# Start-up rework: W_sa^T loaded into borrowed esum and e_raw buffers, x staged from the first slot, and the start-up sums and dot products reordered

A Trainium2 kernel in raw Bass, reviewed for correctness before it was run.

## The reference

~~~python
import numpy as np
import jax
import jax.numpy as jnp
def _softmax(x, axis=-1):
    return jax.nn.softmax(x, axis=axis)
def _gelu(x):
    return jax.nn.gelu(x, approximate=True)
def _silu(x):
    return jax.nn.silu(x)
def _sigmoid(x):
    return jax.nn.sigmoid(x)
def _layernorm(x, axis=-1, eps=1e-5):
    m = jnp.mean(x, axis=axis, keepdims=True)
    v = jnp.var(x, axis=axis, keepdims=True)
    return (x - m) / jnp.sqrt(v + eps)
def _scatter_add(tgt, idx, src, axis=0):
    return tgt.at[idx].add(src)
def _segment_sum(src, seg, n):
    return jax.ops.segment_sum(src, seg, n)
kernel_name = 'mk_adj_resnorm_d1_adj_512_d124f0'
def setup_inputs(seed: int = 0):
    np.random.seed(seed)
    _w = jnp.asarray
    def _rec_inputs():
        import jax
        import jax.numpy as jnp
        _gk = jax.random.key(seed)
        x = -0.0005963 + 1.001 * jax.random.normal(jax.random.fold_in(_gk, 1), (3327, 512), jnp.float32)
        _w = (1.0 + jnp.arange(3327, dtype=jnp.float32)) ** -0.5
        _w = _w / _w.mean()
        _pij = jnp.clip(0.00480914 * _w[:, None] * _w[None, :], 0.0, 1.0)
        _a = jax.random.uniform(jax.random.fold_in(_gk, 2), (3327, 3327)) < _pij
        _af = _a.astype(jnp.float32)
        adj = _af
        return x, adj
    x, adj = _rec_inputs()
    def _L0_gnn_setup():
        import jax, jax.numpy as jnp
        import numpy as np
        N = 6144
        D_IN = 512
        D_OUT = 512
        DENSITY = 0.005
        key = jax.random.key(seed)
        ks = jax.random.split(key, 12)
        x = jax.random.normal(ks[0], (N, D_IN), dtype=jnp.float32)
        adj_a = (jax.random.uniform(ks[1], (N, N)) < DENSITY).astype(jnp.float32)
        adj_b = (jax.random.uniform(ks[2], (N, N)) < DENSITY).astype(jnp.float32)
        W_sa = jax.random.normal(ks[3], (D_IN, D_OUT), dtype=jnp.float32) * (1.414 / np.sqrt(D_IN + D_OUT))
        a_sa = jax.random.normal(ks[4], (1, 2 * D_OUT), dtype=jnp.float32) * (1.414 / np.sqrt(1 + 2 * D_OUT))
        stdv = 1.0 / np.sqrt(D_OUT)
        W_gcnb = jax.random.uniform(ks[5], (D_IN, D_OUT), minval=-stdv, maxval=stdv, dtype=jnp.float32)
        b_gcnb = jax.random.uniform(ks[6], (D_OUT,), minval=-stdv, maxval=stdv, dtype=jnp.float32)
        s = 1.0 / np.sqrt(2 * D_IN)
        Wa = jax.random.uniform(ks[7], (1, 2 * D_IN), minval=-s, maxval=s, dtype=jnp.float32)
        ba = jax.random.uniform(ks[8], (1,), minval=-s, maxval=s, dtype=jnp.float32)
        Wb = jax.random.uniform(ks[9], (1, 2 * D_IN), minval=-s, maxval=s, dtype=jnp.float32)
        bb = jax.random.uniform(ks[10], (1,), minval=-s, maxval=s, dtype=jnp.float32)
        return {'x': x, 'adj_a': adj_a, 'adj_b': adj_b, 'W_sa': W_sa, 'a_sa': a_sa, 'W_gcnb': W_gcnb, 'b_gcnb': b_gcnb, 'Wa': Wa, 'ba': ba, 'Wb': Wb, 'bb': bb}
    _L0_gnn_all = _L0_gnn_setup()
    _L0_gnn_in = {k: v for k, v in _L0_gnn_all.items() if k in ('W_sa', 'a_sa', 'W_gcnb', 'b_gcnb', 'Wa', 'ba', 'Wb', 'bb', )}
    del _L0_gnn_all
    return {
        "x": x,
        "adj": adj,
        "L0_gnn_W_sa": _L0_gnn_in["W_sa"],
        "L0_gnn_a_sa": _L0_gnn_in["a_sa"],
        "L0_gnn_W_gcnb": _L0_gnn_in["W_gcnb"],
        "L0_gnn_b_gcnb": _L0_gnn_in["b_gcnb"],
        "L0_gnn_Wa": _L0_gnn_in["Wa"],
        "L0_gnn_ba": _L0_gnn_in["ba"],
        "L0_gnn_Wb": _L0_gnn_in["Wb"],
        "L0_gnn_bb": _L0_gnn_in["bb"],
    }
def reference(x, adj, L0_gnn_W_sa, L0_gnn_a_sa, L0_gnn_W_gcnb, L0_gnn_b_gcnb, L0_gnn_Wa, L0_gnn_ba, L0_gnn_Wb, L0_gnn_bb):
    import jax
    import jax.numpy as jnp
    def _L0_gnn_ref(x, adj_a, adj_b, W_sa, a_sa, W_gcnb, b_gcnb, Wa, ba, Wb, bb):
        import jax, jax.numpy as jnp
        import numpy as np
        N = 6144
        D_IN = 512
        D_OUT = 512
        DENSITY = 0.005
        type_sum_a = adj_a @ x
        type_sum_b = adj_b @ x
        attn_a = jax.nn.sigmoid(jnp.concatenate([type_sum_a, x], axis=1) @ Wa.T + ba)
        attn_b = jax.nn.sigmoid(jnp.concatenate([type_sum_b, x], axis=1) @ Wb.T + bb)
        h = x @ W_sa
        Hd = h.shape[1]
        s_left = h @ a_sa[0, :Hd]
        s_right = h @ a_sa[0, Hd:]
        scores = s_left[:, None] + s_right[None, :]
        e = jnp.where(adj_a != 0, jnp.exp(-jax.nn.leaky_relu(scores, 0.01)), 0.0)
        attn = e / (jnp.sum(e, axis=1, keepdims=True) + 1e-05)
        x_a = attn @ h
        x_b = adj_b @ (x @ W_gcnb) + b_gcnb
        return jax.nn.sigmoid(attn_a * x_a + attn_b * x_b)
    x = _layernorm(x + _L0_gnn_ref(x, adj, adj, L0_gnn_W_sa, L0_gnn_a_sa, L0_gnn_W_gcnb, L0_gnn_b_gcnb, L0_gnn_Wa, L0_gnn_ba, L0_gnn_Wb, L0_gnn_bb), axis=-1)
    return x
_drawn_inputs = setup_inputs
def setup_inputs(seed=0):
    import zlib
    import numpy as np
    out = dict(_drawn_inputs(seed))
    spreads = {}
    factors = {'L0_gnn_a_sa': 3.283, 'L0_gnn_b_gcnb': 21.63, 'L0_gnn_Wa': 3.196}
    for name, (base, spread) in spreads.items():
        noise = np.random.default_rng([zlib.crc32(name.encode()), seed]).standard_normal(out[name].shape)
        drawn = base * np.exp(spread * noise) if base else spread * noise
        out[name] = jnp.asarray(drawn.astype(out[name].dtype))
    for name, factor in factors.items():
        out[name] = (out[name] * factor).astype(out[name].dtype)
    return out
~~~

## The kernel before

This version passed the check below.

~~~python
from contextlib import ExitStack
import concourse.bass as bass
from concourse import mybir
ALU = mybir.AluOpType
ACT = mybir.ActivationFunctionType
AX_X = mybir.AxisListType.X
F32 = mybir.dt.float32
F32R = mybir.dt.float32r
BF16 = mybir.dt.bfloat16
P = 128
SLOPE = 0.01
EPS_ATTN = 1e-5
EPS_NORM = 1e-5
RING = 3
E_RING = 2
STAGES = 4
def chunks_of(tiles):
    sizes = [5, 4, 4, 5, 4, 4]
    assert sum(sizes) == tiles and len(sizes) % RING == 0 and len(sizes) % E_RING == 0
    return [(sum(sizes[:c]), n) for c, n in enumerate(sizes)]
def groups_of(tiles):
    sizes = [3] * 8 + [2]
    assert sum(sizes) == tiles and 2 * len(sizes) % RING == 0
    return [(sum(sizes[:g]), n) for g, n in enumerate(sizes)]
def adj_resnorm_kernel(nc, x, adj_t, w_sa, w_sa_t, a_sa, w_gcnb, b_gcnb, wa, ba, wb, bb, out):
    TILES, _, D = x.shape
    KT = D // P
    CHUNKS = chunks_of(TILES)
    NC = len(CHUNKS)
    GROUPS = groups_of(TILES)
    EARLY = 2 * len(GROUPS)
    LAST = TILES - 1
    STAGED_X, STAGED_W = KT, KT + TILES
    assert TILES % 2 == 0
    with ExitStack() as ctx:
        def sb(name, shape, dt=F32):
            return ctx.enter_context(nc.sbuf_tensor(name, shape, dt))
        def psum(name, shape):
            return ctx.enter_context(nc.psum_tensor(name, shape, F32))
        def sem(name):
            return ctx.enter_context(nc.semaphore(name))
        x_hi = sb("x_hi", [P, TILES, D], F32R)
        x_lo = sb("x_lo", [P, TILES, D], F32R)
        w_hi = sb("w_hi", [P, 2, KT, D], F32R)
        w_lo = sb("w_lo", [P, 2, KT, D], F32R)
        width = [CHUNKS[s][1] for s in range(RING)]
        adj = [sb(f"adj{s}", [P, width[s], P]) for s in range(RING)]
        adj_r = [sb(f"adj_r{s}", [P, width[s], P], F32R) for s in range(RING)]
        e_hi = [sb(f"e_hi{s}", [P, width[s], P], F32R) for s in range(RING)]
        e_lo = [sb(f"e_lo{s}", [P, width[s], P], F32R) for s in range(RING)]
        e_raw = [sb(f"e_raw{s}", [P, max(width), P]) for s in range(E_RING)]
        esum = sb("esum", [P, 2, NC, P])
        zt_hi = sb("zt_hi", [P, 2, D], F32R)
        zt_lo = sb("zt_lo", [P, 2, D], F32R)
        work = sb("work", [P, STAGES, D])
        stage = [work[:, n, :] for n in range(STAGES)]
        zs = work[:, 0:2, :]
        y = [work[:, 2, :], work[:, 3, :]]
        x_row = sb("x_row", [P, D])
        product = sb("product", [P, D], BF16)
        v_l = sb("v_l", [P, D])
        v_r = sb("v_r", [P, D])[:, :]
        work_a = [v[:, :].rearrange("p (k m) -> p k m", k=KT) for v in (v_l, x_row)]
        w_gate = sb("w_gate", [P, 2, 2, D])
        bias_row = v_r
        ident = sb("ident", [P, P])
        ones = sb("ones", [P, P])
        diag = sb("diag", [P, P])
        l_row = sb("l_row", [P, 2, P])
        r_col = sb("r_col", [P, TILES])
        r_neg = sb("r_neg", [P, TILES])
        a_col = sb("a_col", [P, 2, KT])
        gate_bias = sb("gate_bias", [P, 2])
        row_cols = sb("row_cols", [P, 2, 3])
        held_cols = sb("held_cols", [P, 3])
        gate_z = sb("gate_z", [P, 2])
        denom = sb("denom", [P, 2, 4])
        gates = sb("gates", [P, 2, 2])
        inverse = sb("inverse", [P, 2])
        row_w = sb("row_w", [P, 2])
        alpha = sb("alpha", [P, 2])
        stats = sb("stats", [P, 2, 6])
        factor = sb("factor", [P, 8])
        scratch = sb("scratch", [P, 16])
        norm = sb("norm", [P, 2, 2])
        z1 = [psum(f"z1_{n}", [P, D]) for n in range(2)]
        z2 = [psum(f"z2_{n}", [P, D]) for n in range(2)]
        zt = [psum(f"zt_{n}", [P, D]) for n in range(2)]
        proj = psum("proj", [P, D])
        misc = psum("misc", [P, D])
        l_psum = misc[:, 0:P]
        den_psum = misc[:, P:P + 1]
        staged = [sem(f"staged{n}") for n in range(STAGES)]
        vectors = sem("vectors")
        a_loaded = sem("a_loaded")
        bias_loaded = sem("bias_loaded")
        adj_loaded = [sem(f"adj_loaded{s}") for s in range(RING)]
        stored = [sem(f"stored{n}") for n in range(2)]
        ident_zero, ident_ready = sem("ident_zero"), sem("ident_ready")
        ones_ready = sem("ones_ready")
        a_spread, v_summed, v_ready = sem("a_spread"), sem("v_summed"), sem("v_ready")
        w_hi_ready, w_lo_ready = sem("w_hi_ready"), sem("w_lo_ready")
        x_hi_ready, r_dot, r_ready, x_lo_ready = sem("x_hi_ready"), sem("r_dot"), sem("r_ready"), sem("x_lo_ready")
        bias_neg = sem("bias_neg")
        cols_held = sem("cols_held")
        row_joined, row_dots, diag_ready = sem("row_joined"), sem("row_dots"), sem("diag_ready")
        l_spread, l_ready = sem("l_spread"), sem("l_ready")
        relu_done, exp_done, adj_r_ready = sem("relu_done"), sem("exp_done"), sem("adj_r_ready")
        masked, e_hi_ready, e_lo_ready, esum_ready = sem("masked"), sem("e_hi_ready"), sem("e_lo_ready"), sem("esum_ready")
        adj_r_used, parts_used, den_ready = sem("adj_r_used"), sem("parts_used"), sem("den_ready")
        z_dots, gate_exp = sem("z_dots"), sem("gate_exp")
        gate_denoms, gates_ready = sem("gate_denoms"), sem("gates_ready")
        denoms, inverses, alpha_ready, zs_ready = sem("denoms"), sem("inverses"), sem("alpha_ready"), sem("zs_ready")
        zt_ready, zt_hi_ready, zt_lo_ready = sem("zt_ready"), sem("zt_hi_ready"), sem("zt_lo_ready")
        proj_ready, u_ready, tanh_ready = sem("proj_ready"), sem("u_ready"), sem("tanh_ready")
        y_steps, stats_ready = sem("y_steps"), sem("stats_ready")
        factor_ready, moment_steps, norm_ready, y_ready = (sem(n) for n in ("factor_ready", "moment_steps",
                                                                            "norm_ready", "y_ready"))
        block = ctx.enter_context(nc.Block())
        def since(eng, s, value):
            if not isinstance(value, int) or value > 0:
                eng.wait_ge(s, value)
        def for_tiles(eng, tile, start=0):
            for t in range(start, 2):
                tile(t, t)
            with eng.Fori(1, TILES // 2 - 1) as pair:
                tile(pair * 2, 0)
                tile(pair * 2 + 1, 1)
            tile(LAST - 1, 0)
        def piece(t, c):
            return t * NC + (EARLY + c + (NC if last(t) else 0))
        def copied(t, c):
            return t * NC + (EARLY - 2 * NC + c)
        def adj_landed(eng, base, c):
            eng.wait_ge(adj_loaded[c % RING], base + (c // RING + 1) * 16)
        def loads_before(t, again=True):
            return t * (NC // RING * 16) + (EARLY // RING + (NC // RING if last(t) and again else 0)) * 16
        def first(t):
            return isinstance(t, int) and t == 0
        def last(t):
            return isinstance(t, int) and t == LAST
        def has_older(t):
            return not isinstance(t, int) or t >= 2
        def x_rows(t):
            if isinstance(t, int):
                return x_hi[:, t, :].bitcast(F32), x_lo[:, t, :].bitcast(F32)
            return tuple(v[:, bass.ds(t, 1), :].rearrange("p o d -> p (o d)").bitcast(F32) for v in (x_hi, x_lo))
        @block.sync
        def _(sp):
            def load_stage(n):
                before = n - STAGES
                if 0 <= before < STAGED_X:
                    sp.wait_ge(v_summed, 2 * (before + 1))
                elif STAGED_X <= before < STAGED_W:
                    sp.wait_ge(x_lo_ready, before - STAGED_X + 1)
                elif before >= STAGED_W:
                    sp.wait_ge(w_lo_ready, before - STAGED_W + 1)
                if n < STAGED_X:
                    rows = w_sa_t[n]
                elif n < STAGED_W:
                    rows = x[n - STAGED_X]
                else:
                    rows = (w_sa, w_gcnb)[(n - STAGED_W) // KT][(n - STAGED_W) % KT]
                sp.dma_start(stage[n % STAGES], rows).then_inc(staged[n % STAGES], 16)
            def load_adj(t, c, copies, masks):
                j, n = CHUNKS[c]
                since(sp, adj_r_ready, copies)
                since(sp, masked, masks)
                sp.dma_start(adj[c % RING][:, :, :], adj_t[t, :, j:j + n, :]).then_inc(adj_loaded[c % RING], 16)
            def store(t, parity):
                sp.wait_ge(y_ready, t + 1)
                sp.dma_start(out[t], y[parity]).then_inc(stored[parity], 16)
            sp.dma_start(a_col[:, :, :], a_sa).then_inc(a_loaded, 16)
            for n in range(KT):
                load_stage(n)
            for n, w in enumerate((wa, wb)):
                sp.dma_start(w_gate[:, n, :, :].rearrange("p h d -> p (h d)"),
                             w.to_broadcast([P, 2 * D])).then_inc(vectors, 16)
            for n, b in enumerate((ba, bb)):
                sp.dma_start(gate_bias[:, n:n + 1], b.to_broadcast([P, 1])).then_inc(vectors, 16)
            for g, (j, n) in enumerate(GROUPS):
                for jt in range(j, j + n):
                    load_stage(STAGED_X + jt)
            def tile(t, parity):
                for c in range(NC):
                    if isinstance(t, int) and t < 2:
                        load_adj(t, c, EARLY, t * NC + (c - RING + 1))
                    else:
                        load_adj(t, c, 0, t * NC + (c - RING + 1))
                    if first(t):
                        for w in range(2 * KT * c // NC, 2 * KT * (c + 1) // NC):
                            load_stage(STAGED_W + w)
                if first(t):
                    sp.wait_ge(x_lo_ready, TILES)
                    sp.dma_start(bias_row, b_gcnb.to_broadcast([P, D])).then_inc(bias_loaded, 16)
                if has_older(t):
                    store(t - 2, parity)
            for_tiles(sp, tile)
            for c in range(NC):
                load_adj(LAST, c, copied(LAST, c) - (RING - 1), LAST * NC + min(c - RING + 1, 0))
            for c in range(NC):
                load_adj(LAST, c, copied(LAST, NC), LAST * NC + (c - RING + 1))
            store(LAST - 2, 1)
            store(LAST - 1, 0)
            store(LAST, 1)
            for n in range(2):
                sp.wait_ge(stored[n], 16 * TILES // 2)
        @block.gpsimd
        def _(pool):
            nc.gpsimd.memset(ident[:, :], 0.0).then_inc(ident_zero, 1)
            pool.wait_ge(ident_zero, 1)
            nc.gpsimd.affine_select(out=ident[:, :], in_=ident[:, :], compare_op=ALU.not_equal, fill=1.0, base=0,
                                    pattern=[[-1, P]], channel_multiplier=1).then_inc(ident_ready, 1)
            nc.gpsimd.memset(ones[:, :], 1.0).then_inc(ones_ready, 1)
            for n, value in enumerate((0.5, 1.0 / D, 0.25, EPS_NORM, -0.5, 1.5, 1.0)):
                nc.gpsimd.memset(factor[:, n:n + 1], value).then_inc(factor_ready, 1)
            pool.wait_ge(factor_ready, 7)
            def split_w(k, m):
                n = STAGED_W + m * KT + k
                pool.wait_ge(staged[n % STAGES], 16 * (n // STAGES + 1))
                pool.wait_ge(w_hi_ready, m * KT + k + 1)
                nc.gpsimd.tensor_tensor(w_lo[:, m, k, :], stage[n % STAGES], w_hi[:, m, k, :].bitcast(F32),
                                        ALU.subtract).then_inc(w_lo_ready, 1)
            for m in range(2):
                for k in range(KT):
                    split_w(k, m)
            def moments(t, parity):
                s, m = stats[:, parity, :], scratch
                pool.wait_ge(stats_ready, t + 1)
                steps = [
                    (m[:, 0:2], s[:, 1:3], s[:, 4:6], ALU.add),
                    (m[:, 2:3], s[:, 1:2], s[:, 4:5], ALU.subtract),
                    (m[:, 3:4], m[:, 2:3], m[:, 2:3], ALU.mult),
                    (m[:, 4:6], m[:, 0:2], factor[:, 0:2], ALU.mult),
                    (m[:, 6:7], m[:, 3:4], factor[:, 2:3], ALU.mult),
                    (m[:, 7:8], m[:, 5:6], m[:, 6:7], ALU.add),
                    (m[:, 8:9], m[:, 7:8], factor[:, 3:4], ALU.add),
                    (m[:, 9:10], m[:, 8:9], factor[:, 4:5], ALU.pow),
                    (m[:, 10:11], m[:, 9:10], m[:, 9:10], ALU.mult),
                    (m[:, 11:12], m[:, 10:11], m[:, 8:9], ALU.mult),
                    (m[:, 12:13], m[:, 11:12], factor[:, 4:5], ALU.mult),
                    (m[:, 13:14], m[:, 12:13], factor[:, 5:6], ALU.add),
                    (norm[:, parity, 1:2], m[:, 13:14], m[:, 9:10], ALU.mult),
                    (norm[:, parity, 0:1], m[:, 4:5], factor[:, 6:7], ALU.mult),
                ]
                for n, (dst, a, b, op) in enumerate(steps):
                    if n:
                        pool.wait_ge(moment_steps, t * (len(steps) - 1) + n)
                    ins = nc.gpsimd.tensor_tensor(dst, a, b, op)
                    ins.then_inc(moment_steps if n < len(steps) - 1 else norm_ready, 1)
            for_tiles(pool, moments)
            moments(LAST, 1)
        @block.scalar
        def _(act):
            def w_part(k, m):
                n = STAGED_W + m * KT + k
                act.wait_ge(staged[n % STAGES], 16 * (n // STAGES + 1))
                nc.scalar.copy(w_hi[:, m, k, :], stage[n % STAGES]).then_inc(w_hi_ready, 1)
            def x_part(jt):
                n = STAGED_X + jt
                act.wait_ge(staged[n % STAGES], 16 * (n // STAGES + 1))
                nc.scalar.copy(x_hi[:, jt, :], stage[n % STAGES]).then_inc(x_hi_ready, 1)
            def weights(t, parity, c):
                j, n = CHUNKS[c]
                e = e_raw[c % E_RING]
                if c == 0:
                    act.wait_ge(l_ready, t + 1)
                if first(t):
                    act.wait_ge(r_ready, j + n)
                since(act, esum_ready, t * NC + (c - E_RING + 1))
                for k in range(n):
                    ins = nc.scalar.activation(e[:, k, :], l_row[:, parity, :], ACT.Relu,
                                                bias=r_col[:, j + k:j + k + 1])
                ins.then_inc(relu_done, 1)
                act.wait_ge(relu_done, t * NC + (c + 1))
                for k in range(n):
                    ins = nc.scalar.activation(e[:, k, :], e[:, k, :], ACT.Exp, scale=SLOPE - 1.0,
                                                bias=r_neg[:, j + k:j + k + 1])
                ins.then_inc(exp_done, 1)
            def adjacency(t, c):
                adj_landed(act, loads_before(t, again=False), c)
                act.wait_ge(adj_r_used, copied(t, c) - (RING - 1))
                nc.scalar.copy(adj_r[c % RING][:, :, :], adj[c % RING][:, :, :]).then_inc(adj_r_ready, 1)
            def load_early(number):
                g, t = number // 2, number % 2
                j, n = GROUPS[g]
                since(act, adj_r_ready, number - RING + 1)
                act.dma_start(adj[number % RING][:, 0:n, :], adj_t[t, :, j:j + n, :]) \
                    .then_inc(adj_loaded[number % RING], 16)
            def adjacency_early(number):
                n = GROUPS[number // 2][1]
                if number + RING - 1 < EARLY:
                    load_early(number + RING - 1)
                act.wait_ge(adj_loaded[number % RING], (number // RING + 1) * 16)
                since(act, adj_r_used, number - RING + 1)
                nc.scalar.copy(adj_r[number % RING][:, 0:n, :], adj[number % RING][:, 0:n, :]) \
                    .then_inc(adj_r_ready, 1)
            def gate_exps(t, parity):
                act.wait_ge(z_dots, t * 2 + 2)
                act.wait_ge(cols_held, t + 1)
                for g in range(2):
                    nc.scalar.activation(denom[:, parity, g:g + 1], gate_z[:, g:g + 1], ACT.Exp, scale=-1.0,
                                         bias=held_cols[:, g:g + 1])
                nc.scalar.activation(row_w[:, parity:parity + 1], held_cols[:, 2:3], ACT.Exp,
                                     scale=-SLOPE).then_inc(gate_exp, 1)
            def zt_part(t, h):
                act.wait_ge(zt_ready, t * 2 + (2 - h))
                since(act, proj_ready, t * 2 - h)
                nc.scalar.copy(zt_hi[:, h, :], zt[h][:, :]).then_inc(zt_hi_ready, 1)
            def tanh_half(t, parity):
                act.wait_ge(u_ready, t + 1)
                nc.scalar.activation(y[parity], y[parity], ACT.Tanh, scale=0.5).then_inc(tanh_ready, 1)
            for number in range(RING - 1):
                load_early(number)
            act.wait_ge(v_summed, 2 * KT - 1)
            nc.scalar.copy(v_r, zt[1][:, :]).then_inc(v_ready, 1)
            for jt in range(GROUPS[0][1]):
                x_part(jt)
            for g in range(len(GROUPS)):
                if g + 1 < len(GROUPS):
                    for jt in range(GROUPS[g + 1][0], sum(GROUPS[g + 1])):
                        x_part(jt)
                for t in range(2):
                    adjacency_early(2 * g + t)
                if g == 0:
                    act.wait_ge(v_summed, 2 * KT)
                    nc.scalar.copy(v_l[:, :], zt[0][:, :]).then_inc(v_ready, 1)
                if g == 7:
                    weights(0, 0, 0)
                    weights(0, 0, 1)
            def tile(t, parity):
                for c in range(NC):
                    if not (first(t) and c < 2):
                        weights(t, parity, c)
                    if has_older(t):
                        adjacency(t, c)
                    if first(t):
                        for w in range(2 * KT * c // NC, 2 * KT * (c + 1) // NC):
                            w_part(w % KT, w // KT)
                    if c == 3 and not first(t):
                        gate_exps(t - 1, 1 - parity)
                        if has_older(t):
                            tanh_half(t - 2, parity)
                    if c == 5 and not first(t):
                        zt_part(t - 1, 1)
                        zt_part(t - 1, 0)
            for_tiles(act, tile)
            for c in range(NC):
                adjacency(LAST, c)
                if c < 2:
                    weights(LAST, 1, c)
                if c == 2:
                    gate_exps(LAST - 1, 0)
                    tanh_half(LAST - 2, 1)
            zt_part(LAST - 1, 1)
            zt_part(LAST - 1, 0)
            weights(LAST, 1, 2)
            weights(LAST, 1, 3)
            gate_exps(LAST, 1)
            weights(LAST, 1, 4)
            tanh_half(LAST - 1, 0)
            weights(LAST, 1, 5)
            zt_part(LAST, 1)
            zt_part(LAST, 0)
            tanh_half(LAST, 1)
        @block.tensor
        def _(pe):
            def sum_v():
                pe.wait_ge(a_spread, 2 * KT)
                for k in range(KT):
                    pe.wait_ge(staged[k], 16)
                    for h in (1, 0):
                        nc.tensor.matmul(zt[h][:, :], work_a[h][:, k, :], stage[k], start=(k == 0),
                                         stop=(k == KT - 1)).then_inc(v_summed, 1)
            def spread_l(t):
                pe.wait_ge(diag_ready, t + 1)
                nc.tensor.matmul(l_psum, ones[:, :], diag[:, :], start=True, stop=True).then_inc(l_spread, 1)
            def sum_z2(buffer, parity, j, n):
                for k in range(n):
                    jt = j + k
                    nc.tensor.matmul(z2[parity][:, :], buffer[:, k, :], x_hi[:, jt, :], start=(jt == 0), stop=False)
                    ins = nc.tensor.matmul(z2[parity][:, :], buffer[:, k, :], x_lo[:, jt, :], start=False,
                                           stop=(jt == TILES - 1))
                ins.then_inc(adj_r_used, 1)
            def early(g, t):
                j, n = GROUPS[g]
                number = 2 * g + t
                pe.wait_ge(adj_r_ready, number + 1)
                pe.wait_ge(x_lo_ready, j + n)
                sum_z2(adj_r[number % RING], t, j, n)
            def chunk_z2(t, parity, c):
                pe.wait_ge(adj_r_ready, copied(t, c) + 1)
                if c == 0:
                    pe.wait_ge(zs_ready, t * 2 - 2)
                sum_z2(adj_r[c % RING], parity, *CHUNKS[c])
            def chunk_z1(t, parity, c):
                j, n = CHUNKS[c]
                s = c % RING
                pe.wait_ge(e_lo_ready, t * NC + (c + 1))
                for k in range(n):
                    jt = j + k
                    nc.tensor.matmul(z1[parity][:, :], e_hi[s][:, k, :], x_hi[:, jt, :], start=(jt == 0), stop=False)
                    nc.tensor.matmul(z1[parity][:, :], e_hi[s][:, k, :], x_lo[:, jt, :], start=False, stop=False)
                    ins = nc.tensor.matmul(z1[parity][:, :], e_lo[s][:, k, :], x_hi[:, jt, :], start=False,
                                           stop=(jt == TILES - 1))
                ins.then_inc(parts_used, 1)
            def denominator(t, parity):
                pe.wait_ge(esum_ready, t * NC + NC)
                pe.wait_ge(l_ready, TILES if last(t) else t + 2)
                since(pe, denoms, t)
                for c in range(NC):
                    ins = nc.tensor.matmul(den_psum, esum[:, parity, c, :], ones[:, 0:1], start=(c == 0),
                                            stop=(c == NC - 1))
                ins.then_inc(den_ready, 1)
            def turn(t, h):
                pe.wait_ge(zs_ready, t * 2 + (2 - h))
                since(pe, zt_lo_ready, t * 2 - h)
                for k in range(KT):
                    ins = nc.tensor.transpose(zt[h][:, k * P:(k + 1) * P], zs[:, h, k * P:(k + 1) * P], ident[:, :])
                ins.then_inc(zt_ready, 1)
            def project(t, h):
                pe.wait_ge(zt_lo_ready, t * 2 + (2 - h))
                if h == 1:
                    if first(t):
                        pe.wait_ge(w_lo_ready, 2 * KT)
                    since(pe, u_ready, t)
                for k in range(KT):
                    for a, b in ((zt_hi, w_hi), (zt_hi, w_lo), (zt_lo, w_hi)):
                        ins = nc.tensor.matmul(proj[:, :], a[:, h, k * P:(k + 1) * P], b[:, h, k, :],
                                               start=(h == 1 and k == 0 and a is zt_hi and b is w_hi),
                                               stop=(h == 0 and k == KT - 1 and a is zt_lo))
                ins.then_inc(proj_ready, 1)
            sum_v()
            for g in range(len(GROUPS)):
                for t in range(2):
                    early(g, t)
                if g == 6:
                    spread_l(0)
            def tile(t, parity):
                for c in range(NC):
                    if has_older(t):
                        chunk_z2(t, parity, c)
                    chunk_z1(t, parity, c)
                    if c == 0:
                        since(pe, denoms, t - 1)
                        spread_l(t + 1)
                    if c == 2 and not first(t):
                        turn(t - 1, 1)
                        turn(t - 1, 0)
                    if c == 4 and not first(t):
                        project(t - 1, 1)
                        project(t - 1, 0)
                denominator(t, parity)
            for_tiles(pe, tile)
            for c in range(NC):
                chunk_z2(LAST, 1, c)
                if c == 2:
                    turn(LAST - 1, 1)
                    turn(LAST - 1, 0)
            chunk_z1(LAST, 1, 0)
            project(LAST - 1, 1)
            project(LAST - 1, 0)
            for c in range(1, NC):
                chunk_z1(LAST, 1, c)
                if c == 4:
                    turn(LAST, 1)
            denominator(LAST, 1)
            project(LAST, 1)
            turn(LAST, 0)
            project(LAST, 0)
        @block.vector
        def _(dve):
            def dot(in0, in1, scale, start, accum, done, count):
                since(dve, done, count)
                nc.vector.tensor_tensor_reduce(product[:, :], in0, in1, scale, start, ALU.mult, ALU.add,
                                               accum).then_inc(done, 1)
            dve.wait_ge(a_loaded, 16)
            dve.wait_ge(ones_ready, 1)
            for h in (1, 0):
                for k in range(KT):
                    nc.vector.tensor_scalar(work_a[h][:, k, :], ones[:, :], a_col[:, h, k:k + 1], None, ALU.mult) \
                        .then_inc(a_spread, 1)
            dve.wait_ge(vectors, 16 * 4)
            nc.vector.tensor_scalar(gate_bias[:, :], gate_bias[:, :], -1.0, None, ALU.mult).then_inc(bias_neg, 1)
            dve.wait_ge(bias_neg, 1)
            dve.wait_ge(v_ready, 1)
            def sources(g):
                j, n = GROUPS[g]
                for jt in range(j, j + n):
                    item = STAGED_X + jt
                    dve.wait_ge(staged[item % STAGES], 16 * (item // STAGES + 1))
                    dot(stage[item % STAGES], v_r, 1.0, 0.0, r_col[:, jt:jt + 1], r_dot, jt)
                    dve.wait_ge(x_hi_ready, jt + 1)
                    nc.vector.tensor_tensor(x_lo[:, jt, :], stage[item % STAGES], x_hi[:, jt, :].bitcast(F32),
                                            ALU.subtract).then_inc(x_lo_ready, 1)
                dve.wait_ge(r_dot, j + n)
                nc.vector.tensor_scalar(r_neg[:, j:j + n], r_col[:, j:j + n], -SLOPE, None, ALU.mult) \
                    .then_inc(r_ready, n)
            def target(t, parity):
                hi, lo = x_rows(t)
                nc.vector.tensor_tensor(x_row[:, :], hi, lo, ALU.add).then_inc(row_joined, 1)
                dve.wait_ge(row_joined, t + 1)
                dot(x_row[:, :], v_l[:, :], 1.0, 0.0, row_cols[:, parity, 2:3], row_dots, t * 3)
                for g in range(2):
                    dot(x_row[:, :], w_gate[:, g, 1, :], -1.0, gate_bias[:, g:g + 1], row_cols[:, parity, g:g + 1],
                        row_dots, t * 3 + (g + 1))
                since(dve, l_spread, t)
                dve.wait_ge(row_dots, t * 3 + 3)
                nc.vector.tensor_scalar(diag[:, :], ident[:, :], row_cols[:, parity, 2:3], None, ALU.mult) \
                    .then_inc(diag_ready, 1)
            def hold_cols(t, parity):
                nc.vector.tensor_copy(held_cols[:, :], row_cols[:, parity, :]).then_inc(cols_held, 1)
            def l_copy(t, parity):
                dve.wait_ge(l_spread, t + 1)
                nc.vector.tensor_copy(l_row[:, parity, :], l_psum).then_inc(l_ready, 1)
            def parts(t, parity, c):
                n = CHUNKS[c][1]
                s = c % RING
                e = e_raw[c % E_RING][:, 0:n, :]
                count = t * NC + (c + 1)
                dve.wait_ge(exp_done, count)
                adj_landed(dve, loads_before(t), c)
                if has_older(t) and not last(t):
                    dve.wait_ge(adj_r_ready, copied(t, c) + 1)
                nc.vector.scalar_tensor_tensor(e, adj[s][:, :, :], 0.0, e, ALU.not_equal, ALU.mult) \
                    .then_inc(masked, 1)
                dve.wait_ge(masked, count)
                since(dve, parts_used, t * NC + (c - RING + 1))
                nc.vector.tensor_copy(e_hi[s][:, :, :], e).then_inc(e_hi_ready, 1)
                dve.wait_ge(e_hi_ready, count)
                nc.vector.tensor_tensor(e_lo[s][:, :, :], e, e_hi[s][:, :, :].bitcast(F32), ALU.subtract) \
                    .then_inc(e_lo_ready, 1)
                if c == 0:
                    since(dve, den_ready, t - 1)
                nc.vector.tensor_reduce(esum[:, parity, c, :], e.rearrange("p j i -> p i j"), AX_X, ALU.add) \
                    .then_inc(esum_ready, 1)
            def gate_dots(t, parity):
                if last(t):
                    dve.wait_ge(adj_r_used, copied(LAST, NC))
                else:
                    dve.wait_ge(parts_used, t * NC + NC)
                for g in range(2):
                    dot(z2[parity][:, :], w_gate[:, g, 0, :], 1.0, 0.0, gate_z[:, g:g + 1], z_dots, t * 2 + g)
            def scale_z2(t, parity):
                dve.wait_ge(gate_exp, t + 1)
                nc.vector.tensor_scalar(denom[:, parity, 0:2], denom[:, parity, 0:2], 1.0, None, ALU.add) \
                    .then_inc(gate_denoms, 1)
                dve.wait_ge(gate_denoms, t + 1)
                nc.vector.reciprocal(gates[:, parity, :], denom[:, parity, 0:2]).then_inc(gates_ready, 1)
                dve.wait_ge(gates_ready, t + 1)
                if first(t):
                    dve.wait_ge(w_lo_ready, 2 * KT)
                    dve.wait_ge(bias_loaded, 16)
                since(dve, zt_ready, t * 2)
                nc.vector.tensor_scalar(zs[:, 1, :], z2[parity][:, :], gates[:, parity, 1:2], None, ALU.mult) \
                    .then_inc(zs_ready, 1)
            def scale_z1(t, parity):
                dve.wait_ge(den_ready, t + 1)
                nc.vector.tensor_scalar(denom[:, parity, 2:3], den_psum, row_w[:, parity:parity + 1], EPS_ATTN,
                                        ALU.mult, ALU.add).then_inc(denoms, 1)
                dve.wait_ge(denoms, t + 1)
                nc.vector.reciprocal(inverse[:, parity:parity + 1], denom[:, parity, 2:3]).then_inc(inverses, 1)
                dve.wait_ge(inverses, t + 1)
                nc.vector.scalar_tensor_tensor(alpha[:, parity:parity + 1], gates[:, parity, 0:1],
                                               row_w[:, parity:parity + 1], inverse[:, parity:parity + 1], ALU.mult,
                                               ALU.mult).then_inc(alpha_ready, 1)
                dve.wait_ge(alpha_ready, t + 1)
                nc.vector.tensor_scalar(zs[:, 0, :], z1[parity][:, :], alpha[:, parity:parity + 1], None, ALU.mult) \
                    .then_inc(zs_ready, 1)
            def zt_rest(t, h):
                dve.wait_ge(zt_hi_ready, t * 2 + (2 - h))
                since(dve, proj_ready, t * 2 - h)
                nc.vector.tensor_tensor(zt_lo[:, h, :], zt[h][:, :], zt_hi[:, h, :].bitcast(F32),
                                        ALU.subtract).then_inc(zt_lo_ready, 1)
            def add_bias(t, parity):
                dve.wait_ge(proj_ready, t * 2 + 2)
                if has_older(t):
                    dve.wait_ge(stored[parity], (t - parity) * 8)
                nc.vector.scalar_tensor_tensor(y[parity], bias_row, gates[:, parity, 1:2], proj[:, :],
                                               ALU.mult, ALU.add).then_inc(u_ready, 1)
            def residual(t, parity):
                hi, lo = x_rows(t)
                dve.wait_ge(tanh_ready, t + 1)
                nc.vector.scalar_tensor_tensor(y[parity], y[parity], 0.5, lo, ALU.mult, ALU.add).then_inc(y_steps, 1)
                dve.wait_ge(y_steps, t * 2 + 1)
                nc.vector.scalar_tensor_tensor(y[parity], y[parity], 0.5, hi, ALU.add, ALU.add).then_inc(y_steps, 1)
                dve.wait_ge(y_steps, t * 2 + 2)
                nc.vector.bn_stats(stats[:, parity, :], y[parity]).then_inc(stats_ready, 1)
            def normalise(t, parity):
                dve.wait_ge(norm_ready, t + 1)
                nc.vector.tensor_scalar(y[parity], y[parity], norm[:, parity, 0:1], norm[:, parity, 1:2],
                                        ALU.subtract, ALU.mult).then_inc(y_ready, 1)
            for g in range(len(GROUPS)):
                sources(g)
                if g == 2:
                    dve.wait_ge(v_ready, 2)
                    dve.wait_ge(x_lo_ready, GROUPS[0][1])
                    target(0, 0)
                if g == 7:
                    l_copy(0, 0)
            def tile(t, parity):
                for c in range(NC):
                    parts(t, parity, c)
                    if c == 0:
                        if not first(t):
                            hold_cols(t - 1, 1 - parity)
                            dve.wait_ge(cols_held, t)
                        target(t + 1, 1 - parity)
                    if c == 2:
                        if has_older(t):
                            add_bias(t - 2, parity)
                        if not first(t):
                            gate_dots(t - 1, 1 - parity)
                    if c == 3:
                        l_copy(t + 1, 1 - parity)
                        if not first(t):
                            scale_z2(t - 1, 1 - parity)
                            scale_z1(t - 1, 1 - parity)
                    if c == 4 and has_older(t):
                        residual(t - 2, parity)
                    if c == 5:
                        if not first(t):
                            zt_rest(t - 1, 1)
                            zt_rest(t - 1, 0)
                        if has_older(t):
                            normalise(t - 2, parity)
            for_tiles(dve, tile)
            add_bias(LAST - 2, 1)
            hold_cols(LAST - 1, 0)
            gate_dots(LAST - 1, 0)
            scale_z2(LAST - 1, 0)
            scale_z1(LAST - 1, 0)
            dve.wait_ge(gate_exp, LAST)
            hold_cols(LAST, 1)
            residual(LAST - 2, 1)
            zt_rest(LAST - 1, 1)
            zt_rest(LAST - 1, 0)
            for c in range(3):
                parts(LAST, 1, c)
            normalise(LAST - 2, 1)
            parts(LAST, 1, 3)
            gate_dots(LAST, 1)
            parts(LAST, 1, 4)
            scale_z2(LAST, 1)
            add_bias(LAST - 1, 0)
            parts(LAST, 1, 5)
            residual(LAST - 1, 0)
            zt_rest(LAST, 1)
            normalise(LAST - 1, 0)
            scale_z1(LAST, 1)
            zt_rest(LAST, 0)
            add_bias(LAST, 1)
            residual(LAST, 1)
            normalise(LAST, 1)
def kernel(x, adj, L0_gnn_W_sa, L0_gnn_a_sa, L0_gnn_W_gcnb, L0_gnn_b_gcnb, L0_gnn_Wa, L0_gnn_ba, L0_gnn_Wb,
           L0_gnn_bb):
    import numpy as np
    import concourse.bacc as bacc
    from concourse.bass_utils import run_bass_kernel_spmd
    x = np.asarray(x)
    adj = np.asarray(adj)
    nodes, d = x.shape
    tiles = -(-nodes // P)
    x_pad = np.zeros((tiles * P, d), x.dtype)
    x_pad[:nodes] = x
    adj_pad = np.zeros((tiles * P, tiles * P), adj.dtype)
    adj_pad[:nodes, :nodes] = adj
    adj_t = adj_pad.reshape(tiles, P, tiles, P).transpose(0, 3, 2, 1)
    arrays = {
        "x": x_pad.reshape(tiles, P, d),
        "adj_t": adj_t,
        "w_sa": np.asarray(L0_gnn_W_sa).reshape(d // P, P, d),
        "w_sa_t": np.asarray(L0_gnn_W_sa).T.reshape(d // P, P, d),
        "a_sa": np.asarray(L0_gnn_a_sa).reshape(2, d // P, P).transpose(2, 0, 1),
        "w_gcnb": np.asarray(L0_gnn_W_gcnb).reshape(d // P, P, d),
        "b_gcnb": np.asarray(L0_gnn_b_gcnb).reshape(1, d),
        "wa": np.asarray(L0_gnn_Wa),
        "ba": np.asarray(L0_gnn_ba).reshape(1, 1),
        "wb": np.asarray(L0_gnn_Wb),
        "bb": np.asarray(L0_gnn_bb).reshape(1, 1),
    }
    arrays = {f"{name}_dram": np.ascontiguousarray(a) for name, a in arrays.items()}
    nc = bacc.Bacc("TRN2", target_bir_lowering=False, num_devices=1)
    args = [nc.dram_tensor(name, a.shape, mybir.dt.from_np(a.dtype), kind="ExternalInput").ap()
            for name, a in arrays.items()]
    out = nc.dram_tensor("out_dram", (tiles, P, d), F32, kind="ExternalOutput").ap()
    adj_resnorm_kernel(nc, *args, out)
    r = run_bass_kernel_spmd(nc, [arrays], core_ids=[0])
    return np.asarray(r.results[0]["out_dram"]).reshape(tiles * P, d)[:nodes]
~~~

## The change

The change takes the four blocks of transposed `W_sa` out of the four-slot staging ring, so that tiles of `x` can be fetched and split from the very start. The blocks go into `esum`, which stays idle until the main loop, and `e_raw[1]`, which stays idle until `g == 7`, and each block has its own semaphore. TensorE now finishes `v_r` before `v_l` and starts as soon as each operand piece is ready. The first group's `x_lo` splits run before the dots that need `v_r`, so they overlap with the weight sums.

~~~diff
--- before.py
+++ after.py
@@ -29,9 +29,9 @@
     NC = len(CHUNKS)
     GROUPS = groups_of(TILES)
     EARLY = 2 * len(GROUPS)
     LAST = TILES - 1
-    STAGED_X, STAGED_W = KT, KT + TILES
+    STAGED_W = TILES
     assert TILES % 2 == 0
     with ExitStack() as ctx:
         def sb(name, shape, dt=F32):
             return ctx.enter_context(nc.sbuf_tensor(name, shape, dt))
@@ -57,8 +57,10 @@
         zs = work[:, 0:2, :]
         y = [work[:, 2, :], work[:, 3, :]]
         x_row = sb("x_row", [P, D])
         product = sb("product", [P, D], BF16)
+        w_t = [esum[:, :, :, :].rearrange("p t c i -> p (t c i)")[:, k * D:(k + 1) * D] for k in range(3)]
+        w_t.append(e_raw[1][:, 0:KT, :].rearrange("p k i -> p (k i)"))
         v_l = sb("v_l", [P, D])
         v_r = sb("v_r", [P, D])[:, :]
         work_a = [v[:, :].rearrange("p (k m) -> p k m", k=KT) for v in (v_l, x_row)]
         w_gate = sb("w_gate", [P, 2, 2, D])
@@ -92,8 +94,9 @@
         den_psum = misc[:, P:P + 1]
         staged = [sem(f"staged{n}") for n in range(STAGES)]
         vectors = sem("vectors")
         a_loaded = sem("a_loaded")
+        w_t_loaded = [sem(f"w_t_loaded{k}") for k in range(KT)]
         bias_loaded = sem("bias_loaded")
         adj_loaded = [sem(f"adj_loaded{s}") for s in range(RING)]
         stored = [sem(f"stored{n}") for n in range(2)]
         ident_zero, ident_ready = sem("ident_zero"), sem("ident_ready")
@@ -148,18 +151,15 @@
         @block.sync
         def _(sp):
             def load_stage(n):
                 before = n - STAGES
-                if 0 <= before < STAGED_X:
-                    sp.wait_ge(v_summed, 2 * (before + 1))
-                elif STAGED_X <= before < STAGED_W:
-                    sp.wait_ge(x_lo_ready, before - STAGED_X + 1)
+                if 0 <= before < STAGED_W:
+                    sp.wait_ge(x_lo_ready, before + 1)
+                    sp.wait_ge(r_dot, before + 1)
                 elif before >= STAGED_W:
                     sp.wait_ge(w_lo_ready, before - STAGED_W + 1)
-                if n < STAGED_X:
-                    rows = w_sa_t[n]
-                elif n < STAGED_W:
-                    rows = x[n - STAGED_X]
+                if n < STAGED_W:
+                    rows = x[n]
                 else:
                     rows = (w_sa, w_gcnb)[(n - STAGED_W) // KT][(n - STAGED_W) % KT]
                 sp.dma_start(stage[n % STAGES], rows).then_inc(staged[n % STAGES], 16)
             def load_adj(t, c, copies, masks):
@@ -170,18 +170,19 @@
             def store(t, parity):
                 sp.wait_ge(y_ready, t + 1)
                 sp.dma_start(out[t], y[parity]).then_inc(stored[parity], 16)
             sp.dma_start(a_col[:, :, :], a_sa).then_inc(a_loaded, 16)
-            for n in range(KT):
+            for k in range(KT):
+                sp.dma_start(w_t[k], w_sa_t[k]).then_inc(w_t_loaded[k], 16)
+            for n in range(STAGES):
                 load_stage(n)
             for n, w in enumerate((wa, wb)):
                 sp.dma_start(w_gate[:, n, :, :].rearrange("p h d -> p (h d)"),
                              w.to_broadcast([P, 2 * D])).then_inc(vectors, 16)
             for n, b in enumerate((ba, bb)):
                 sp.dma_start(gate_bias[:, n:n + 1], b.to_broadcast([P, 1])).then_inc(vectors, 16)
-            for g, (j, n) in enumerate(GROUPS):
-                for jt in range(j, j + n):
-                    load_stage(STAGED_X + jt)
+            for n in range(STAGES, TILES):
+                load_stage(n)
             def tile(t, parity):
                 for c in range(NC):
                     if isinstance(t, int) and t < 2:
                         load_adj(t, c, EARLY, t * NC + (c - RING + 1))
@@ -256,9 +257,9 @@
                 n = STAGED_W + m * KT + k
                 act.wait_ge(staged[n % STAGES], 16 * (n // STAGES + 1))
                 nc.scalar.copy(w_hi[:, m, k, :], stage[n % STAGES]).then_inc(w_hi_ready, 1)
             def x_part(jt):
-                n = STAGED_X + jt
+                n = jt
                 act.wait_ge(staged[n % STAGES], 16 * (n // STAGES + 1))
                 nc.scalar.copy(x_hi[:, jt, :], stage[n % STAGES]).then_inc(x_hi_ready, 1)
             def weights(t, parity, c):
                 j, n = CHUNKS[c]
@@ -311,12 +312,12 @@
                 act.wait_ge(u_ready, t + 1)
                 nc.scalar.activation(y[parity], y[parity], ACT.Tanh, scale=0.5).then_inc(tanh_ready, 1)
             for number in range(RING - 1):
                 load_early(number)
-            act.wait_ge(v_summed, 2 * KT - 1)
-            nc.scalar.copy(v_r, zt[1][:, :]).then_inc(v_ready, 1)
             for jt in range(GROUPS[0][1]):
                 x_part(jt)
+            act.wait_ge(v_summed, KT)
+            nc.scalar.copy(v_r, zt[1][:, :]).then_inc(v_ready, 1)
             for g in range(len(GROUPS)):
                 if g + 1 < len(GROUPS):
                     for jt in range(GROUPS[g + 1][0], sum(GROUPS[g + 1])):
                         x_part(jt)
@@ -365,13 +366,13 @@
             tanh_half(LAST, 1)
         @block.tensor
         def _(pe):
             def sum_v():
-                pe.wait_ge(a_spread, 2 * KT)
-                for k in range(KT):
-                    pe.wait_ge(staged[k], 16)
-                    for h in (1, 0):
-                        nc.tensor.matmul(zt[h][:, :], work_a[h][:, k, :], stage[k], start=(k == 0),
+                for h in (1, 0):
+                    for k in range(KT):
+                        pe.wait_ge(a_spread, (1 - h) * KT + k + 1)
+                        pe.wait_ge(w_t_loaded[k], 16)
+                        nc.tensor.matmul(zt[h][:, :], work_a[h][:, k, :], w_t[k], start=(k == 0),
                                          stop=(k == KT - 1)).then_inc(v_summed, 1)
             def spread_l(t):
                 pe.wait_ge(diag_ready, t + 1)
                 nc.tensor.matmul(l_psum, ones[:, :], diag[:, :], start=True, stop=True).then_inc(l_spread, 1)
@@ -482,18 +483,22 @@
                         .then_inc(a_spread, 1)
             dve.wait_ge(vectors, 16 * 4)
             nc.vector.tensor_scalar(gate_bias[:, :], gate_bias[:, :], -1.0, None, ALU.mult).then_inc(bias_neg, 1)
             dve.wait_ge(bias_neg, 1)
-            dve.wait_ge(v_ready, 1)
             def sources(g):
                 j, n = GROUPS[g]
                 for jt in range(j, j + n):
-                    item = STAGED_X + jt
+                    item = jt
                     dve.wait_ge(staged[item % STAGES], 16 * (item // STAGES + 1))
-                    dot(stage[item % STAGES], v_r, 1.0, 0.0, r_col[:, jt:jt + 1], r_dot, jt)
+                    if g > 0:
+                        dot(stage[item % STAGES], v_r, 1.0, 0.0, r_col[:, jt:jt + 1], r_dot, jt)
                     dve.wait_ge(x_hi_ready, jt + 1)
                     nc.vector.tensor_tensor(x_lo[:, jt, :], stage[item % STAGES], x_hi[:, jt, :].bitcast(F32),
                                             ALU.subtract).then_inc(x_lo_ready, 1)
+                if g == 0:
+                    dve.wait_ge(v_ready, 1)
+                    for jt in range(j, j + n):
+                        dot(stage[jt % STAGES], v_r, 1.0, 0.0, r_col[:, jt:jt + 1], r_dot, jt)
                 dve.wait_ge(r_dot, j + n)
                 nc.vector.tensor_scalar(r_neg[:, j:j + n], r_col[:, j:j + n], -SLOPE, None, ALU.mult) \
                     .then_inc(r_ready, n)
             def target(t, parity):
~~~

## The check

The check is the build for the chip, then a run in the instruction-level simulator with its race detector on. The run must end, and the outputs must be finite and agree with the reference within bounds. The ways it can end:

A. it passes
B. a data race: two accesses to the same memory (SBUF, PSUM or DRAM) that nothing orders, a PSUM bank conflict among them
C. a semaphore race: a wait that different increments can meet, or an increment or clear that is not ordered with a wait and can change what the wait sees
D. deadlock or hang: instructions wait on each other for ever, whether the build finds the cycle, the simulator stops, or the run times out
E. NaN or inf turns up in an output or on the way
F. wrong values: finite, but they differ from the reference by more than the check allows
G. a read of memory that was never written or still holds another tile's data, or an access out of bounds
H. the build refuses the kernel: no space, an operand or instruction that the hardware rules do not allow, or a check of the builder such as low-precision accumulation
I. the chip stops the program with an error

## The review, before the run

Numbers: `TILES` = 26, `KT` = `STAGES` = 4, `NC` = 6, `EARLY` = 18, `STAGED_W` = 26.

**Borrowed buffers (highest risk).** `esum` holds 2·6·128 = 1536 floats, exactly three 512-float blocks. `e_raw[1]` is five blocks of 128 wide, so `0:KT` gives a contiguous 512. Both are F32, as the stage slots were.
- Only the SP DMAs write `w_t[k]`, and only `sum_v` reads it, after `pe.wait_ge(w_t_loaded[k], 16)`.
- The next writer of `e_raw[1]` is ACT in `weights(0, 0, 1)` at `g == 7`. ACT passed `act.wait_ge(v_summed, 2 * KT)` at `g == 0`, so all eight matmuls are done.
- The next writer of `esum` is DVE in `parts(0, 0, 0)`. DVE passed `dve.wait_ge(v_ready, 2)` at `g == 2`, which follows that same ACT wait.
- `denominator` reads `esum` only after `esum_ready` counts all six chunks, so no weight bytes remain in what it reads.

**Stage ring.** Items are now 0..25 for x and 26..33 for weights. Because `KT` equals `STAGES`, every item keeps its old slot.
- Item 26 waits for 16·(26//4+1) = 112. Slot 2 has received items 2, 6, 10, 14, 18, 22 and 26, seven loads, which is 112.
- Reuse by items 4..29 waits for `x_lo_ready` and `r_dot` at `before + 1`, at most 26 each, and both semaphores reach 26.
- Items 30..33 wait for `w_lo_ready` 1..4.
- The ACT read of a slot is covered because `x_lo` waits for `x_hi_ready`, and `w_lo` for `w_hi_ready`.
- In group 0 the dots come after the splits, so `x_lo_ready` alone would let item 4 overwrite slot 0 under dot 0. The added `sp.wait_ge(r_dot, before + 1)` closes that.

**Counts in the sums.** DVE fills `work_a[1]` and then `work_a[0]`. The wait `(1 - h) * KT + k + 1` gives 1..4 and then 5..8, which matches. `v_summed` reaches 4 exactly when `zt[1]` is complete, and ACT waits for `KT` = 4 before copying `v_r`. It reaches 8 before the `v_l` copy.
- ACT reads `zt[1]` while TensorE fills `zt[0]`, and these are different banks.
- `v_l` and `x_row` double as `work_a`. They are overwritten only after count 8, by ACT directly and by DVE through `v_ready` 2.

**v_r.** Group 0's dots wait for `v_ready` 1, and later groups follow in program order. The `bias_row` DMA overwrites `v_r` at the end of SP's tile 0. By then SP has waited for `r_dot` 26 when loading item 29, so every dot has read it.

**Deadlock.** SP first blocks at item 4, after issuing `a_col`, all `w_t`, items 0..3 and the `vectors` loads. Item 4 needs dot 0, which needs `v_ready` 1. That needs ACT to finish x 0..2 (already loaded) and TensorE to finish four matmuls, whose operands need only `a_spread` and `w_t_loaded`. DVE issues every `a_spread` before any wait that depends on ACT. ACT copies `v_r` before asking for x 3..5, so it never waits for item 4 while holding back the copy. Later, `x_part(jt)` needs split and dot `jt - 4`, which are always behind it. DVE's wait for `v_ready` 2 at `g == 2` is met by ACT at the end of `g == 0`.

**Product scratch.** Dots 0..2 wait for `r_dot` 0..2 and dot 3 waits for 3, so the writes of `product` stay ordered. `r_neg` still waits for `j + n`.

**Build.** No SBUF is added, and four semaphores bring the total to about 65. Merging dims with `rearrange` and then slicing is plain contiguous addressing. No reference to `STAGED_X` remains.

**Numerics.** Operands, dtypes and accumulation order over k are the same as before.

The place that deserves the least trust is the reuse of `esum` and `e_raw[1]`, because its ordering is only transitive through `v_summed` and `v_ready`. The chain is complete.

A 93%, B 3%, C 1%, D 1%, E 0.3%, F 0.5%, G 0.4%, H 0.6%, I 0.2%.

Forecast: A.

## The result

The version passed the check.

## Why

The passing run settles that the build accepted the kernel, that no race was reported, and that the outputs were within bounds. The reasons below come from the code. No run with a part left out is shown, so each slip named here is marked not run.

**Borrowed `esum` and `e_raw[1]`.** The four `w_t` blocks have one reader, `sum_v`, and each matmul follows `pe.wait_ge(w_t_loaded[k], 16)`.
- ACT first overwrites `e_raw[1]` in `weights(0, 0, 1)`, at `g == 7`. At `g == 0` it has passed `act.wait_ge(v_summed, 2 * KT)`, the eighth and last matmul.
- DVE first overwrites `esum` in `parts(0, 0, 0)`, after `dve.wait_ge(v_ready, 2)` at `g == 2`. The second increment of `v_ready` comes from ACT after that same wait.
- Borrowing a buffer that a main-loop engine writes before this chain closes would have been a race (not run).

**Stage release.** Group 0 now splits tiles 0, 1 and 2 first and takes their dots afterwards. `x_lo_ready` 1 therefore no longer says that dot 0 has read slot 0. Item 4 has `before` = 0, and `sp.wait_ge(r_dot, before + 1)` makes its load wait for dot 0. Without that line the load could overwrite the slot under the dot (not run).

**The cycle that does not close.** In ACT code order, `x_part` 0..2 comes first, then the `v_r` copy, then `x_part` 3..5 at the start of the `g` loop. Item 4 waits for `r_dot` 1, `r_dot` 1 waits for `v_ready` 1, and `v_ready` 1 needs only tiles 0..2 and four matmuls. The matmuls need only `a_spread` and `w_t_loaded`. This holds because `GROUPS[0][1]` is 3, no more than `STAGES` = 4. With five tiles in group 0, and `adj` slots wide enough to load them, ACT would stand at `x_part(4)`, before the copy, waiting for a load that itself waits for the copy: a deadlock (not run).

**Counts of the sums.** With `h` outside, `v_summed` reaches 4 when `zt[1]` is complete, so `act.wait_ge(v_summed, KT)` is exact. In the old order, with `k` outside, 4 would have meant two of the four blocks, a partial `v_r`, and a read of a bank TensorE was still writing (not run). The `a_spread` waits of 1..4 and 5..8 match the DVE order, `h` = 1 first.

**The `v_r` alias.** `bias_row` is `v_r`. Its DMA comes after SP has loaded item 29 in tile 0, whose release waits for `r_dot` 26. All the dots that read `v_r` have completed by then.

**Renumbered slots.** The four removed items were one full turn of the ring, so each x tile and each weight block keeps its slot, and its expected count falls by 16. Item 26 expects 112 on `staged[2]`, which is the seventh load of that slot.

The evidence does not settle whether the start-up became faster, because no timing is shown. Nor does it settle which waits are redundant: a pass does not show that each one was needed.

## On a chip

The two memory claims that carry over are that ACT may read `zt[1]` while TensorE writes `zt[0]`, which the Trainium skill's PSUM page allows for different banks, and that 16 on a private `w_t_loaded[k]` means the whole block has landed, which its DMA page supports. Chip behaviour of the `Exp` and `Tanh` tables and any gain in time are left open; no chip run and no timing is shown.

## The review in hindsight

The forecast of A was right. The deciding step was to follow the reordered group 0 into the ring release: "`x_lo_ready` alone would let item 4 overwrite slot 0 under dot 0", closed by the added `r_dot` wait. It then checked that this new wait forms no cycle, from the line "ACT copies `v_r` before asking for x 3..5".

There is one small gap. The review says that DVE's wait for `v_ready` 2 is met by ACT at the end of `g == 0`, without saying what ACT passes in `adjacency_early` on the way. The code closes it: `adjacency_early(0)` and `adjacency_early(1)` wait for `adj_r_used` at -2 and -1, which `since` skips, so ACT needs nothing from TensorE there beyond `v_summed`. The review also did not state that the release is safe from deadlock only while group 0 holds at most `STAGES` tiles, although its count for tiles 0..2 implies it.

## What to carry to other kernels

When two reads of a ring slot change places, check which of them the release semaphore stands for; here the split used to come last and in group 0 the dot now does, so the release needs both counts. When a release gains a wait, walk the new edge back through every engine in code order and compare the number of items needed before the first release with the ring's depth. When an idle buffer is borrowed for start-up, find the first later writer on each engine and the wait on that engine which follows the last borrowed read.
